# A change to a kernel

A Trainium2 kernel in raw Bass. Each change is traced through the code before it is run; then its result is given, and at the end why.

## The inputs

From the reference program:

~~~python
kernel_name = 'mk_gnn_ffn_d1_gnn_r8_6d8924'
_drawn_inputs = setup_inputs
def setup_inputs(seed: int=0):
    np.random.seed(seed)
    _w = jnp.asarray
    def _rec_inputs():
        import jax
        import jax.numpy as jnp
        _gk = jax.random.key(seed)
        x = -0.0003713 + 1 * jax.random.normal(jax.random.fold_in(_gk, 1), (6250, 256), jnp.float32)
        src = jax.random.randint(jax.random.fold_in(_gk, 2), (200000,), 0, 6250, jnp.int32)
        dst = jax.random.randint(jax.random.fold_in(_gk, 3), (200000,), 0, 6250, jnp.int32)
        _o = jnp.argsort(dst, stable=True)
        src = src[_o]
        dst = dst[_o]
        edge_type_8 = jax.random.randint(jax.random.fold_in(_gk, 12), (200000,), 0, 8, jnp.int32)
        return (x, src, dst, edge_type_8)
    x, src, dst, edge_type_8 = _rec_inputs()
    def _L0_gnn_setup():
        import jax, jax.numpy as jnp
        import numpy as np
        N, E, D, R, L = (6250, 31250, 256, 8, 3)
        key = jax.random.key(seed)
        k = jax.random.split(key, 7)
        scale = 1.0 / np.sqrt(D)
        x = jax.random.normal(k[0], (N, D), dtype=jnp.float32)
        edge_index = jax.random.randint(k[1], (2, E), 0, N, dtype=jnp.int64)
        edge_type = jax.random.randint(k[2], (E,), 0, R, dtype=jnp.int64)
        W_rel = jax.random.normal(k[3], (L, R, D, D), dtype=jnp.float32) * scale
        W_root = jax.random.normal(k[4], (L, D, D), dtype=jnp.float32) * scale
        bias = jax.random.normal(k[5], (L, D), dtype=jnp.float32) * 0.02
        return {'x': x, 'edge_index': edge_index, 'edge_type': edge_type, 'W_rel': W_rel, 'W_root': W_root, 'bias': bias}
    _L0_gnn_all = _L0_gnn_setup()
    _L0_gnn_in = {k: v for k, v in _L0_gnn_all.items() if k in ('W_rel', 'W_root', 'bias')}
    del _L0_gnn_all
    def _L0_ffn_setup():
        import jax, jax.numpy as jnp
        import numpy as np
        EPS = 1e-08
        key = jax.random.key(seed)
        kx, kw, kb = jax.random.split(key, 3)
        B, S, K, N = (64, 512, 256, 256)
        x = jax.random.normal(kx, (B, S, K), dtype=jnp.float32)
        bound_w = np.sqrt(6.0 / K) / np.sqrt(1.0 + 5.0)
        weight = jax.random.uniform(kw, (N, K), dtype=jnp.float32, minval=-bound_w, maxval=bound_w)
        bound_b = 1.0 / np.sqrt(K)
        bias = jax.random.uniform(kb, (N,), dtype=jnp.float32, minval=-bound_b, maxval=bound_b)
        return {'x': x, 'weight': weight, 'bias': bias}
    _L0_ffn_all = _L0_ffn_setup()
    _L0_ffn_in = {k: v for k, v in _L0_ffn_all.items() if k in ('weight', 'bias')}
    del _L0_ffn_all
    return {'x': x, 'src': src, 'dst': dst, 'edge_type_8': edge_type_8, 'L0_gnn_W_rel': _L0_gnn_in['W_rel'], 'L0_gnn_W_root': _L0_gnn_in['W_root'], 'L0_gnn_bias': _L0_gnn_in['bias'], 'L0_ffn_weight': _L0_ffn_in['weight'], 'L0_ffn_bias': _L0_ffn_in['bias']}
def setup_inputs(seed=0):
    import zlib
    import numpy as np
    out = dict(_drawn_inputs(seed))
    spreads = {}
    factors = {'L0_gnn_bias': 8.0, 'L0_ffn_bias': 200.0}
    for name, (base, spread) in spreads.items():
        noise = np.random.default_rng([zlib.crc32(name.encode()), seed]).standard_normal(out[name].shape)
        drawn = base * np.exp(spread * noise) if base else spread * noise
        out[name] = jnp.asarray(drawn.astype(out[name].dtype))
    for name, factor in factors.items():
        out[name] = (out[name] * factor).astype(out[name].dtype)
    return out
~~~

## The kernel

This version passes the check below. Parts that the changes do not touch are left out, as marked.

~~~python
from contextlib import ExitStack
import concourse.bass as bass
from concourse import mybir
N, D, E, R, L = 6250, 256, 200000, 8, 3
P = 128
KH = D // P
TILES = -(-N // P)
LAST_ROWS = N - (TILES - 1) * P
NP_ = TILES * P
CH = 3
TE = CH * P
TPG = 9
GROUPS = -(-E // (TE * TPG))
TRIPLES = GROUPS * TPG
CHUNKS = TRIPLES * CH
WIN = 16
SLOTS = P + WIN
BLOCKS = -(-TRIPLES // P)
FULL_BLOCKS = TRIPLES // P
LAST_TRIPLES = TRIPLES - FULL_BLOCKS * P
FULL_TRIPLES = E // TE
TAIL = E - FULL_TRIPLES * TE
AHEAD = 3
NO_TYPE = 1 << 17
META = 12
XC = 6
XCHUNKS = 8
LN_EPS = 1e-5
LOG_EPS = 1e-8
assert TRIPLES == FULL_TRIPLES + 2 and 0 < TAIL < TE and BLOCKS == FULL_BLOCKS + 1 and TILES == XC * XCHUNKS + 1
assert WIN * R == P and GROUPS > TILES
def gnn_ffn(nc, x, src, dst, etype, w_rel, w_root, gnn_bias, ffn_w, ffn_b, out):
    fp32, bf16 = mybir.dt.float32, mybir.dt.bfloat16
    i32, u32 = mybir.dt.int32, mybir.dt.uint32
    ALU = mybir.AluOpType
    ACT = mybir.ActivationFunctionType
    AX = mybir.AxisListType.X
    DVE = mybir.EngineType.DVE
    ds = bass.ds
    tables = [nc.dram_tensor(f"node_table{i}", [NP_, D], fp32, kind="Internal").ap() for i in range(2)]
    span_dram = nc.dram_tensor("triple_span", [2, BLOCKS * P], fp32, kind="Internal").ap()
    meta_dram = nc.dram_tensor("group_meta", [GROUPS, META], i32, kind="Internal").ap()
    place_dram = nc.dram_tensor("group_place", [GROUPS, 3], fp32, kind="Internal").ap()
    end_dram = nc.dram_tensor("tile_end", [TILES, 1], i32, kind="Internal").ap()
    ctx = ExitStack()
    with ctx:
        def sb(name, shape, dt):
            return ctx.enter_context(nc.sbuf_tensor(name, shape, dt))
        def at(name, shape, dt, base, offset=0):
            return nc.alloc_sbuf_tensor_at(name, shape, dt, offset=base + offset)
        def sem(name):
            return ctx.enter_context(nc.semaphore(name))
# ... lines 53 to 60 left out
        code_f = sb("code_f", [P, BLOCKS, TE], fp32)
        src_raw = at("src_raw", [P, BLOCKS, TE], i32, wrel_at)
        type_raw = at("type_raw", [P, BLOCKS, TE], i32, wrel_at, edge_bytes)
        assert 2 * edge_bytes <= KH * R * D * 4
        src_f = src_raw[:, :, :].bitcast(fp32)
        key_f = dst_raw[:, :, :].bitcast(fp32)
        wroot = sb("wroot", [P, KH, D], fp32)
        bias_bc = sb("bias_bc", [P, L, D], fp32)
        fbias_bc = sb("fbias_bc", [P, D], fp32)
        agg = sb("agg", [P, KH, R, SLOTS], fp32)
        onehot = sb("onehot", [P, AHEAD, CH, P], fp32)
        onehot_x = sb("onehot_x", [P, CH, P], fp32)
        idx = sb("idx", [P, TRIPLES, CH], u32)
# ... lines 74 to 83 left out
        iota_i = sb("iota_i", [P, TILES * R], i32)
        meta_row = sb("meta_row", [1, GROUPS * META], i32)
        end_row = sb("end_row", [1, TILES + 1], i32)
        x_tile = sb("x_tile", [P, D], fp32)
        xT = sb("xT", [P, KH, P], fp32)
        new_x = sb("new_x", [P, D], fp32)
        eps_col = sb("eps_col", [P, 1], fp32)
        zero_col = sb("zero_col", [P, 1], fp32)
        ident = sb("ident", [P, P], fp32)
        ident_bf = sb("ident_bf", [P, P], bf16)
        stats = sb("stats", [P, XC + 1, 6], fp32)
        moments = sb("moments", [P, TILES + 1, 2], fp32)
        shift = sb("shift", [P, TILES, 1], fp32)
# ... lines 97 to 126 left out
        banks = [ctx.enter_context(nc.psum_tensor(f"bank{i}", [P, 512], fp32)) for i in range(8)]
        seg = [banks[i][:, 0:D].rearrange("p (h n) -> p h n", h=KH) for i in range(3)]
        out_ps = banks[3][:, 0:D]
        place_ps = banks[4][:, 0:P]
        extra_ps = banks[5][:, 0:D].rearrange("p (h n) -> p h n", h=KH)
        extra_out = banks[5][:, D:2 * D]
        lns_ps, lns_sign_ps = banks[5][:, 0:D], banks[5][:, D:2 * D]
        xT_ps = banks[6][:, 0:D].rearrange("p (h n) -> p h n", h=KH)
        root_ps = banks[6][:, D:2 * D]
        mag_ps = banks[7][:, 0:D].rearrange("p (h n) -> p h n", h=KH)
        sgn_ps = banks[7][:, D:D + P].bitcast(bf16).rearrange("p (h n) -> p h n", h=KH)
        x_loaded = [sem(f"x_loaded{c}") for c in range(XCHUNKS)]
        src_padded = sem("src_padded")
        edges_padded = sem("edges_padded")
        x_padded = sem("x_padded")
        src_loaded = sem("src_loaded")
# ... lines 143 to 174 left out
        first_stored = sem("first_stored")
        stored = sem("stored")
        rel_loaded = sem("rel_loaded")
        root_loaded = sem("root_loaded")
# ... lines 179 to 189 left out
        x_tile_loaded = sem("x_tile_loaded")
        xT_ps_ready = sem("xT_ps_ready")
        xT_ready = sem("xT_ready")
        root_ready = sem("root_ready")
        root_used = sem("root_used")
        out_ready = sem("out_ready")
        acc_set = sem("acc_set")
        group_done = sem("group_done")
        code_x_ready = sem("code_x_ready")
        onehot_x_ready = sem("onehot_x_ready")
        seg_x_ready = sem("seg_x_ready")
        sums_x_ready = sem("sums_x_ready")
        out_x_ready = sem("out_x_ready")
        acc_x_added = sem("acc_x_added")
        fin_ready = sem("fin_ready")
        dve_mark, act_mark = sem("dve_mark"), sem("act_mark")
        sp_mark, pe_mark = sem("sp_mark"), sem("pe_mark")
# ... lines 207 to 221 left out
        FULL_EDGES = FULL_BLOCKS * P * TE
        REST = FULL_TRIPLES - FULL_BLOCKS * P
        block = ctx.enter_context(nc.Block())
        @block.sync
        def _(sp):
            def load_weights(l):
                for h in range(KH):
                    sp.dma_start(wrel[:, h, :].rearrange("p (r e) -> p r e", r=R),
                                 w_rel[ds(l, 1), :, h * P:(h + 1) * P, :].rearrange("o r p e -> (o p) r e")).then_inc(rel_loaded, 16)
                sp.dma_start(wroot[:, :, :], w_root[ds(l, 1), :, :].rearrange("o (h p) e -> (o p) h e", p=P)).then_inc(root_loaded, 16)
            for c, (lo, hi) in enumerate(x_chunks):
                end = min(hi, TILES - 1)
                sp.dma_start(x_in[:, lo:end, :], x_full[:, lo:end, :]).then_inc(x_loaded[c], 16)
            sp.wait_ge(x_padded, 1)
            sp.dma_start(x_in[0:LAST_ROWS, TILES - 1, :], x[(TILES - 1) * P:N, :]).then_inc(x_loaded[-1], 16)
            sp.wait_ge(edges_padded, 2)
# ... lines 238 to 243 left out
            sp.dma_start(w_raw[:, :, :], ffn_w.rearrange("(h p) k -> p h k", p=P)).then_inc(ffn_loaded, 16)
            sp.dma_start(bias_bc[:, :, :], gnn_bias.unsqueeze(0).to_broadcast([P, L, D])).then_inc(biases_loaded, 16)
            sp.dma_start(fbias_bc[:, :], ffn_b.unsqueeze(0).to_broadcast([P, D])).then_inc(biases_loaded, 16)
            for c, (lo, hi) in enumerate(x_chunks):
                sp.wait_ge(xn_ready, hi)
                sp.dma_start(tables[0][lo * P:hi * P, :].rearrange("(t p) d -> p t d", p=P), x_in[:, lo:hi, :]).then_inc(first_stored, 16)
            sp.wait_ge(span_taken, 1)
            sp.dma_start(span_dram.rearrange("m (b p) -> (m b) p", p=P), span_rows[:, :]).then_inc(span_stored, 16)
            sp.wait_ge(turned, 11)
            load_weights(0)
            sp.wait_ge(span_stored, 16)
            for m in range(2):
                sp.dma_start(span9[:, m, :], span_dram[m, 0:TRIPLES].rearrange("(g k) -> g k", k=TPG)).then_inc(span_loaded, 16)
            sp.wait_ge(meta_ready, 1)
            sp.dma_start(meta_dram, g_meta[:, :]).then_inc(meta_stored, 16)
            sp.dma_start(place_dram, g_place[:, :]).then_inc(meta_stored, 16)
            sp.wait_ge(meta_stored, 16 * 2)
            sp.dma_start(meta_row[:, :], meta_dram.rearrange("g m -> (g m)").unsqueeze(0)).then_inc(meta_loaded, 16)
            sp.dma_start(place_bc[:, :, :], place_dram.unsqueeze(0).to_broadcast([P, GROUPS, 3])).then_inc(place_loaded, 16)
            sp.wait_ge(ends_ready, 1)
            sp.dma_start(end_dram, tile_i[:, :]).then_inc(ends_stored, 16)
            sp.wait_ge(ends_stored, 16)
            sp.dma_start(end_row[0:1, 1:TILES + 1], end_dram.rearrange("t o -> (t o)").unsqueeze(0)).then_inc(ends_loaded, 16)
            for layer in range(L - 1):
                sp.wait_ge(out_ready, (layer + 1) * GROUPS)
                sp.wait_ge(stored, 16 * TILES * (layer + 1) + 16)
                load_weights(layer + 1)
            sp.wait_ge(out_stored, 16 * TILES)
        @block.gpsimd
        def _(pool):
            count = [0]
            def step(ins):
                count[0] += 1
                ins.then_inc(setup, 1)
                pool.wait_ge(setup, count[0])
            def iota_to(to, of, pattern, base, by_partition):
                step(pool.iota(of, pattern=pattern, base=base, channel_multiplier=by_partition))
                step(pool.tensor_copy(to, of))
            pool.memset(src_raw[:, FULL_BLOCKS, :], 0).then_inc(src_padded, 1)
            pool.memset(dst_raw[:, FULL_BLOCKS, :], 0).then_inc(edges_padded, 1)
            pool.memset(type_raw[:, FULL_BLOCKS, :], NO_TYPE).then_inc(edges_padded, 1)
            step(pool.memset(ident[:, :], 1.0))
            step(pool.affine_select(ident[:, :], ident[:, :], pattern=[[1, P]], compare_op=ALU.is_equal,
                                    fill=0.0, base=0, channel_multiplier=-1))
            pool.tensor_copy(ident_bf[:, :], ident[:, :]).then_inc(ident_ready, 1)
            pool.wait_ge(src_loaded, 16 * 5)
            pool.tensor_copy(src_f, src_raw[:, :, :]).then_inc(src_ready, 1)
            iota_to(tile_code[:, :], iota_i[:, :], [[P * R, TILES], [1, R]], 0, 0)
            iota_to(node_code[:, :], iota_i[:, 0:P], [[R, P]], 0, 0)
# ... lines 293 to 298 left out
            pool.sem_inc(iota_ready, 1)
            pool.wait_ge(idx_ready, 1)
            for layer in range(L):
                if layer == 0:
                    pool.wait_ge(first_stored, 16 * XCHUNKS)
                else:
                    pool.wait_ge(stored, 16 * TILES * layer + 16)
                for g in range(GROUPS):
                    for k in range(TPG if g < GROUPS - 1 else TPG - 1):
                        n = layer * TRIPLES + g * TPG + k
                        if k == 2:
                            tile = min(g, TILES - 1)
                            pool.wait_ge(xT_ps_ready, layer * GROUPS + g + 1)
                            pool.dma_start(x_tile[:, :], tables[layer % 2][tile * P:(tile + 1) * P, :]).then_inc(x_tile_loaded, 16)
                        if n >= TPG:
                            pool.wait_ge(onehot_ready, n - TPG + 1 + AHEAD)
                        for j in range(CH):
                            s = (k * CH + j) * D
                            pool.indirect_dma_start(
                                rows[:, s:s + D], None, tables[layer % 2],
# ... lines 319 to 321 left out
        def _(pe):
# ... lines 323 to 325 left out
            def products(to, hot, k):
                for h in range(KH):
                    for j in range(CH):
                        s = (k * CH + j) * D + h * P
                        last = nc.tensor.matmul(to[:, h, :], rows[:, s:s + P], hot[:, j, :], start=(j == 0), stop=(j == CH - 1))
                return last
            def extra_products(layer, k, more):
                with pe.If(more > 0):
                    pe.wait_ge(rel_loaded, 32 * (layer + 1))
                    with pe.Fori(0, more):
                        with pe.Fori(0, R) as r:
                            done = pe.snap(extras, min_val=0, max_val=1 << 20)
                            pe.wait_ge(onehot_x_ready, done + 1)
                            pe.sem_inc(pe_mark, 1)
                            products(extra_ps, onehot_x, k).then_inc(seg_x_ready, 1)
                            pe.wait_ge(sums_x_ready, done + 1)
                            pe.sem_inc(pe_mark, 1)
                            for h in range(KH):
                                last = nc.tensor.matmul(extra_out, sums_x[:, h, :], wrel[:, h, ds(r * D, D)],
                                                        start=(h == 0), stop=(h == KH - 1))
                            last.then_inc(out_x_ready, 1)
                            pe.reg_add(extras, extras, 1)
            def turn(gg):
                pe.wait_ge(x_tile_loaded, gg * 16 + 16)
                pe.wait_ge(root_used, gg + 1)
                pe.sem_inc(pe_mark, 1)
                for h in range(KH):
                    last = nc.tensor.transpose(xT_ps[:, h, :], x_tile[:, h * P:(h + 1) * P], ident[:, :])
                last.then_inc(xT_ps_ready, 1)
            def group(layer, g):
                gg = g + layer * GROUPS
                more = pe.value_load(meta_row[0:1, ds(g * META + (TPG + 2), 1)], min_val=0, max_val=TILES)
                for k in range(TPG):
                    n = g * TPG + (layer * TRIPLES + k)
                    pe.wait_ge(onehot_ready, n + 1)
                    if k < TPG - 1:
                        pe.wait_ge(gathered[k], gg * (16 * CH) + 16 * CH)
                    else:
                        with pe.If(g < GROUPS - 1):
                            pe.wait_ge(gathered[k], g * (16 * CH) + (layer * (GROUPS - 1) * (16 * CH) + 16 * CH))
                            pe.sem_inc(pe_mark, 1)
                    pe.wait_ge(agg_added, n + 1)
                    pe.sem_inc(pe_mark, 1)
                    products(seg[k % 3], onehot[:, k % AHEAD, :, :], k).then_inc(seg_ready, 1)
                    extra_products(layer, k, more)
                    if k == TPG // 2:
                        turn(gg)
                    if k == TPG - 2:
                        pe.wait_ge(root_loaded, 16 * (layer + 1))
                        pe.wait_ge(xT_ready, gg + 1)
                        pe.sem_inc(pe_mark, 1)
                        for h in range(KH):
                            last = nc.tensor.matmul(root_ps, xT[:, h, :], wroot[:, h, :], start=(h == 0), stop=(h == KH - 1))
                        last.then_inc(root_ready, 1)
                pe.wait_ge(rel_loaded, 32 * (layer + 1))
                pe.wait_ge(agg_ready, gg + 1)
                pe.wait_ge(group_done, gg + 1)
                pe.sem_inc(pe_mark, 1)
                for r in range(R):
                    for h in range(KH):
                        last = nc.tensor.matmul(out_ps, agg[:, h, r, 0:P], wrel[:, h, r * D:(r + 1) * D],
                                                start=(r == 0 and h == 0), stop=(r == R - 1 and h == KH - 1))
                last.then_inc(out_ready, 1)
            pe.wait_ge(ident_ready, 1)
            def turn_edges(of, first_bank):
                for j in range(CH):
                    for b in range(FULL_BLOCKS):
                        last = nc.tensor.transpose(banks[first_bank + j][:, b * P:(b + 1) * P], of[:, b, j * P:(j + 1) * P], ident[:, :])
                    last.then_inc(turned, 1)
            def turn_last(of, bank, first):
                for j in range(CH):
                    c = first + j * LAST_TRIPLES
                    last = nc.tensor.transpose(banks[bank][:, c:c + LAST_TRIPLES], of[0:LAST_TRIPLES, FULL_BLOCKS, j * P:(j + 1) * P],
                                               ident[0:LAST_TRIPLES, 0:LAST_TRIPLES])
                return last
# ... lines 401 to 404 left out
            pe.wait_ge(span_ready, 1)
            nc.tensor.transpose(banks[3][0:2 * BLOCKS, 0:P], span[:, :, :].rearrange("p m b -> p (m b)"), ident[:, :]).then_inc(span_turned, 1)
            pe.wait_ge(code_ready, 1)
            turn_edges(code_f[:, :, :], 4)
# ... lines 409 to 416 left out
            for m in range(KH):
                for kh in range(KH):
                    nc.tensor.transpose(banks[m][:, kh * P:(kh + 1) * P], w_raw[:, m, kh * P:(kh + 1) * P], ident[:, :])
                    nc.tensor.transpose(banks[2 + m][:, :].bitcast(bf16)[:, kh * P:(kh + 1) * P],
                                        w_sgn[:, m, kh * P:(kh + 1) * P], ident_bf[:, :])
                last = nc.tensor.matmul(banks[7][:, m * P:(m + 1) * P], ones[:, :], diag[:, m, :], start=True, stop=True)
            last.then_inc(w_transposed, 1)
            pe.wait_ge(w_taken, 1)
            pe.wait_ge(meta_loaded, 16)
            for layer in range(L - 1):
                with pe.Fori(0, GROUPS) as g:
                    group(layer, g)
            pe.wait_ge(ends_loaded, 16)
            with pe.Fori(0, TILES) as t:
                first = pe.value_load(end_row[0:1, ds(t, 1)], min_val=0, max_val=GROUPS)
                end = pe.value_load(end_row[0:1, ds(t + 1, 1)], min_val=0, max_val=GROUPS)
                with pe.If(end > first):
                    with pe.Fori(first, end) as g:
                        group(L - 1, g)
                pe.wait_ge(sgn_ready, t + 1)
                for h in range(KH):
                    nc.tensor.transpose(sgn_ps[:, h, :], sgn[:, h * P:(h + 1) * P], ident_bf[:, :])
                pe.wait_ge(mag_ready, t + 1)
                for h in range(KH):
                    last = nc.tensor.transpose(mag_ps[:, h, :], mag[:, h * P:(h + 1) * P], ident[:, :])
                last.then_inc(mag_transposed, 1)
                pe.wait_ge(magT_ready, t + 1)
                for h in range(KH):
                    nc.tensor.matmul(lns_ps, magT[:, h, :], wT[:, h, :], start=(h == 0), stop=(h == KH - 1))
                pe.wait_ge(sgnT_ready, t + 1)
                for h in range(KH):
                    last = nc.tensor.matmul(lns_sign_ps, sgnT[:, h, :], wsT[:, h, :], start=(h == 0), stop=(h == KH - 1))
                last.then_inc(lns_ready, 1)
        @block.scalar
        def _(act):
            def sums_of(t):
                return acc[:, ds(t, 1), :].rearrange("p o d -> p (o d)")
            act.sem_inc(stored, 16)
# ... lines 455 to 467 left out
            act.wait_ge(span_turned, 1)
            nc.scalar.copy(span_rows[:, :], banks[3][0:2 * BLOCKS, 0:P]).then_inc(span_taken, 1)
            for a, (to, bank) in enumerate(((code, 4), (key, 0))):
                for j in range(CH):
# ... lines 472 to 476 left out
            for a, to in enumerate((code, key)):
                cols = banks[7][:, a * CH * LAST_TRIPLES:(a + 1) * CH * LAST_TRIPLES]
                nc.scalar.copy(to[:, FULL_BLOCKS * P:TRIPLES, :], cols.rearrange("p (j t) -> p t j", j=CH)).then_inc(keys_taken, 1)
            act.wait_ge(biases_loaded, 32)
            act.wait_ge(first_stored, 16 * XCHUNKS)
            nc.scalar.copy(acc[:, :, :], bias_bc[:, 0:1, :].to_broadcast([P, TILES + 1, D])).then_inc(acc_set, 1)
            act.wait_ge(w_transposed, 1)
            for m in range(KH):
                nc.scalar.copy(wT[:, :, m * P:(m + 1) * P], banks[m][:, 0:D].rearrange("p (h n) -> p h n", h=KH))
                nc.scalar.copy(wsT[:, :, m * P:(m + 1) * P],
                               banks[2 + m][:, :].bitcast(bf16)[:, 0:D].rearrange("p (h n) -> p h n", h=KH))
            nc.scalar.copy(wmax_bc[:, :], banks[7][:, 0:D]).then_inc(w_taken, 1)
            act.wait_ge(ends_loaded, 16)
            def group(layer, g):
                gg = g + layer * GROUPS
                act.wait_ge(xT_ps_ready, gg + 2)
                act.sem_inc(act_mark, 1)
                nc.scalar.copy(xT[:, :, :], xT_ps).then_inc(xT_ready, 1)
                act.wait_ge(out_ready, gg + 1)
                act.sem_inc(act_mark, 1)
                nc.scalar.copy(agg[:, :, :, :].rearrange("p h r s -> p (h r s)"),
                               zero_col[:, :].to_broadcast([P, KH * R * SLOTS])).then_inc(agg_zeroed, 1)
            def groups_of(layer, t):
                first = act.value_load(end_row[0:1, ds(t, 1)], min_val=0, max_val=GROUPS)
                end = act.value_load(end_row[0:1, ds(t + 1, 1)], min_val=0, max_val=GROUPS)
                with act.If(end > first):
                    with act.Fori(first, end) as g:
                        group(layer, g)
                return end
            for layer in range(L - 1):
                with act.Fori(0, TILES) as t:
                    done = t + layer * TILES
                    end = groups_of(layer, t)
                    act.wait_ge(group_done, end + (layer * GROUPS + 1))
                    act.wait_ge(stored, done * 16 + 16)
                    act.sem_inc(act_mark, 1)
                    nc.scalar.activation(new_x[:, :], sums_of(t), ACT.Relu).then_inc(fin_ready, 1)
                    act.wait_ge(fin_ready, done + 1)
                    act.sem_inc(act_mark, 1)
                    nc.scalar.copy(sums_of(t), bias_bc[:, layer + 1, :]).then_inc(acc_set, 1)
                    act.dma_start(tables[(layer + 1) % 2][ds(t * P, P), :], new_x[:, :]).then_inc(stored, 16)
            act.dma_start(xres[:, :], x[0:P, :]).then_inc(x_res_loaded, 16)
            with act.Fori(0, TILES) as t:
                groups_of(L - 1, t)
                act.wait_ge(var_ready, t + (XCHUNKS + 1))
                nc.scalar.activation(moments[:, TILES, 1:2], moments[:, TILES, 1:2], ACT.Sqrt, bias=eps_col[:, :]).then_inc(std_ready, 1)
                act.wait_ge(z_ready, t + 1)
                nc.scalar.activation(sgn[:, :], z[:, :], ACT.Sign).then_inc(sgn_ready, 1)
                act.wait_ge(mag_transposed, t + 1)
                nc.scalar.copy(magT[:, :, :], mag_ps).then_inc(magT_ready, 1)
                nc.scalar.copy(sgnT[:, :, :], sgn_ps).then_inc(sgnT_ready, 1)
                act.wait_ge(lns_ready, t + 1)
                nc.scalar.activation(osgn[:, :], lns_sign_ps, ACT.Sign).then_inc(osgn_ready, 1)
                act.wait_ge(out_done, t + 1)
                act.sem_inc(act_mark, 1)
                with act.If(t < TILES - 1):
                    row = nc.s_assert_within(t * P, 0, (TILES - 2) * P, skip_runtime_bounds_check_because="the branch is taken for the full tiles alone")
                    act.dma_start(out[ds(row, P), :], res[:, :]).then_inc(out_stored, 16)
                with act.Else():
                    act.dma_start(out[(TILES - 1) * P:N, :], res[0:LAST_ROWS, :]).then_inc(out_stored, 16)
                act.wait_ge(out_stored, t * 16 + 16)
                act.sem_inc(act_mark, 1)
                with act.If(t < TILES - 2):
                    row = nc.s_assert_within(t * P + P, P, (TILES - 2) * P, skip_runtime_bounds_check_because="the branch is taken where a full tile follows")
                    act.dma_start(xres[:, :], x[ds(row, P), :]).then_inc(x_res_loaded, 16)
                with act.Else():
                    act.dma_start(xres[0:LAST_ROWS, :], x[(TILES - 1) * P:N, :]).then_inc(x_res_loaded, 16)
# ... lines 544 to 546 left out
        def _(dve):
            def sums_of(t):
                return acc[:, ds(t, 1), :].rearrange("p o d -> p (o d)")
            steps = [0]
            def chained(ins):
                steps[0] += 1
                ins.then_inc(prep_step, 1)
                dve.wait_ge(prep_step, steps[0])
            nc.vector.memset(x_in[:, TILES - 1, :], 0.0).then_inc(x_padded, 1)
            nc.vector.memset(eps_col[:, :], LN_EPS)
            nc.vector.memset(zero_col[:, :], 0.0)
            nc.vector.memset(end_row[0:1, 0:1], 0)
            dve.sem_inc(agg_added, 3)
            dve.sem_inc(root_used, 1)
            dve.sem_inc(group_done, 1)
            def statistics(c):
                lo, hi = x_chunks[c]
                dve.wait_ge(x_loaded[c], 32 if c == XCHUNKS - 1 else 16)
                for t in range(lo, hi):
                    last = nc.vector.bn_stats(stats[:, t - lo, :], x_in[:, t, :])
                last.then_inc(stats_ready, 1)
                dve.wait_ge(stats_ready, c + 1)
                for t in range(lo, hi):
                    last = nc.vector.bn_aggr(moments[:, t, :], stats[:, t - lo, :])
                last.then_inc(var_ready, 1)
            def scales(c):
                lo, hi = x_chunks[c]
                dve.wait_ge(std_ready, c + 1)
                nc.vector.reciprocal(moments[:, lo:hi, 1:2], moments[:, lo:hi, 1:2]).then_inc(inv_ready, 1)
                dve.wait_ge(inv_ready, c + 1)
                nc.vector.scalar_tensor_tensor(shift[:, lo:hi, :], moments[:, lo:hi, 0:1], -1.0, moments[:, lo:hi, 1:2],
                                               ALU.mult, ALU.mult).then_inc(shift_ready, 1)
# ... lines 579 to 639 left out
            def make_onehot(g, k):
                return nc.vector.tensor_tensor(
                    onehot[:, k % AHEAD, :, :], place_ps.unsqueeze(1).to_broadcast([P, CH, P]),
                    key[:, ds(g * TPG + k, 1), :].rearrange("p o c -> p (o c)").unsqueeze(2).to_broadcast([P, CH, P]),
                    ALU.is_equal)
# ... lines 645 to 658 left out
            def extra_tiles(layer, g, k, first, more):
                gg = g + layer * GROUPS
                with dve.If(more > 0):
                    dve.wait_ge(group_done, gg + 1)
                    dve.sem_inc(dve_mark, 1)
                    with dve.Fori(0, more) as i:
                        tile = nc.s_assert_within(first + i, 0, TILES - 1, skip_runtime_bounds_check_because="the group's greatest destination lies in the last of these tiles")
                        with dve.Fori(0, R) as r:
                            done = dve.snap(extras, min_val=0, max_val=1 << 20)
                            nc.vector.tensor_scalar(code_x[:, :], code[:, ds(g * TPG + k, 1), :].rearrange("p o c -> p (o c)"),
                                                    tile_code[:, ds(tile * R + r, 1)], None, ALU.subtract).then_inc(code_x_ready, 1)
                            dve.wait_ge(code_x_ready, done + 1)
                            dve.sem_inc(dve_mark, 1)
                            nc.vector.tensor_tensor(onehot_x[:, :, :], node_code[:, :].unsqueeze(1).to_broadcast([P, CH, P]),
                                                    code_x[:, :].unsqueeze(2).to_broadcast([P, CH, P]), ALU.is_equal).then_inc(onehot_x_ready, 1)
                            dve.wait_ge(seg_x_ready, done + 1)
                            dve.sem_inc(dve_mark, 1)
                            nc.vector.tensor_copy(sums_x[:, :, :], extra_ps).then_inc(sums_x_ready, 1)
                            dve.wait_ge(out_x_ready, done + 1)
                            dve.sem_inc(dve_mark, 1)
                            nc.vector.tensor_tensor(sums_of(tile), extra_out, sums_of(tile), ALU.add).then_inc(acc_x_added, 1)
                            dve.wait_ge(acc_x_added, done + 1)
                            dve.sem_inc(dve_mark, 1)
                            dve.reg_add(extras, extras, 1)
            def group(layer, g):
                gg = g + layer * GROUPS
                _, places = nc.values_load_multi_w_load_instructions(
                    meta_row[0:1, ds(g * META, TPG)], engines=[DVE], min_val=0, max_val=P - 1,
                    skip_runtime_bounds_check_because="each was masked to a place in a tile")
                root = dve.value_load(meta_row[0:1, ds(g * META + TPG, 1)], min_val=0, max_val=TILES)
                first = dve.value_load(meta_row[0:1, ds(g * META + (TPG + 1), 1)], min_val=0, max_val=TILES - 1)
                more = dve.value_load(meta_row[0:1, ds(g * META + (TPG + 2), 1)], min_val=0, max_val=TILES)
                dve.wait_ge(agg_zeroed, gg + 1)
                dve.sem_inc(dve_mark, 1)
                for k in range(TPG):
                    n = g * TPG + (layer * TRIPLES + k)
                    dve.wait_ge(seg_ready, n + 1)
                    dve.wait_ge(agg_added, n + 3)
                    dve.sem_inc(dve_mark, 1)
                    window = agg[:, :, :, ds(places[k], WIN)]
                    nc.vector.tensor_tensor(window, seg[k % 3].rearrange("p h (r w) -> p h r w", r=R), window, ALU.add).then_inc(agg_added, 1)
                    extra_tiles(layer, g, k, first, more)
                    make_onehot(g, k + AHEAD).then_inc(onehot_ready, 1)
                dve.wait_ge(agg_added, g * TPG + (layer * TRIPLES + TPG + 3))
                dve.sem_inc(dve_mark, 1)
                nc.vector.tensor_tensor(agg[:, :, :, 0:WIN], agg[:, :, :, 0:WIN], agg[:, :, :, P:SLOTS], ALU.add).then_inc(agg_ready, 1)
                dve.wait_ge(root_ready, gg + 1)
                dve.wait_ge(group_done, gg + 1)
                dve.sem_inc(dve_mark, 1)
                nc.vector.tensor_tensor(sums_of(root), root_ps, sums_of(root), ALU.add).then_inc(root_used, 1)
                dve.wait_ge(out_ready, gg + 1)
                dve.wait_ge(root_used, gg + 2)
                dve.sem_inc(dve_mark, 1)
                nc.vector.scalar_tensor_tensor(sums_of(first), out_ps, in_first[:, ds(g, 1)], sums_of(first), ALU.mult, ALU.add)
                nc.vector.scalar_tensor_tensor(sums_of(first + 1), out_ps, in_second[:, ds(g, 1)], sums_of(first + 1),
                                               ALU.mult, ALU.add).then_inc(group_done, 1)
            def groups_of(layer, t):
                start = dve.value_load(end_row[0:1, ds(t, 1)], min_val=0, max_val=GROUPS)
                end = dve.value_load(end_row[0:1, ds(t + 1, 1)], min_val=0, max_val=GROUPS)
                with dve.If(end > start):
                    with dve.Fori(start, end) as g:
                        group(layer, g)
                return end
            for layer in range(L - 1):
                dve.wait_ge(acc_set, layer * TILES + 1)
                with dve.Fori(0, TILES) as t:
                    groups_of(layer, t)
            dve.wait_ge(acc_set, (L - 1) * TILES + 1)
            def link(t, k, ins):
                ins.then_inc(dve_step, 1)
                dve.wait_ge(dve_step, t * 7 + (k + 1))
            with dve.Fori(0, TILES) as t:
# ... lines 731 to 733 left out
                dve.sem_inc(dve_mark, 1)
                nc.vector.scalar_tensor_tensor(x1[:, :], sums_of(t), 0.0, xres[:, :], ALU.max, ALU.add).then_inc(x1_ready, 1)
                dve.wait_ge(x1_ready, t + 1)
                nc.vector.bn_stats(stats[:, 0, :], x1[:, :]).then_inc(stats_ready, 1)
# ... lines 738 to 756 left out
_INS = ["x", "src", "dst", "edge_type_8", "L0_gnn_W_rel", "L0_gnn_W_root", "L0_gnn_bias", "L0_ffn_weight", "L0_ffn_bias"]
_OUTS = [((N, D), "float32")]
def kernel(**inputs):
# ... lines 760 to 765 left out
    for name in _INS:
        a = _np.ascontiguousarray(inputs[name])
        arrays[f"in_{name}_dram"] = a
        args.append(nc.dram_tensor(f"in_{name}_dram", a.shape, _mybir.dt.from_np(a.dtype), kind="ExternalInput").ap())
    for i, (shape, dtype) in enumerate(_OUTS):
        dt = _mybir.dt.from_np(_np.dtype(dtype))
        args.append(nc.dram_tensor(f"out_{i}_dram", shape, dt, kind="ExternalOutput").ap())
# ... lines 773 to 777 left out
~~~

## The check

Each version is built for the chip and then run in the instruction-level simulator with its race detector on. The run must end, and the outputs must be finite and agree with the reference within bounds. A version can fail by a data race, a semaphore race, a deadlock, NaN or inf, wrong values, a read of memory that it has not written, or a refusal by the build. The simulator fills memory that was never written with NaN and refuses most reads of bytes that still belong to an earlier tile.

## Change 1, to the kernel above

~~~diff
--- before.py
+++ after.py
@@ -64,7 +64,7 @@
         assert 2 * edge_bytes <= KH * R * D * 4
         src_f = src_raw[:, :, :].bitcast(fp32)
         key_f = dst_raw[:, :, :].bitcast(fp32)
-        wroot = sb("wroot", [P, KH, D], fp32)
+        wroot = sb("wroot", [P, L, KH, D], fp32)
         bias_bc = sb("bias_bc", [P, L, D], fp32)
         fbias_bc = sb("fbias_bc", [P, D], fp32)
         agg = sb("agg", [P, KH, R, SLOTS], fp32)
@@ -87,6 +87,8 @@
         x_tile = sb("x_tile", [P, D], fp32)
         xT = sb("xT", [P, KH, P], fp32)
         new_x = sb("new_x", [P, D], fp32)
+        nextT = sb("nextT", [P, KH, P], fp32)
+        one_row = sb("one_row", [1, P], fp32)
         eps_col = sb("eps_col", [P, 1], fp32)
         zero_col = sb("zero_col", [P, 1], fp32)
         ident = sb("ident", [P, P], fp32)
@@ -133,6 +135,8 @@
         lns_ps, lns_sign_ps = banks[5][:, 0:D], banks[5][:, D:2 * D]
         xT_ps = banks[6][:, 0:D].rearrange("p (h n) -> p h n", h=KH)
         root_ps = banks[6][:, D:2 * D]
+        nextT_ps = banks[7][:, 0:D].rearrange("p (h n) -> p h n", h=KH)
+        next_ps = banks[7][:, D:2 * D]
         mag_ps = banks[7][:, 0:D].rearrange("p (h n) -> p h n", h=KH)
         sgn_ps = banks[7][:, D:D + P].bitcast(bf16).rearrange("p (h n) -> p h n", h=KH)
         x_loaded = [sem(f"x_loaded{c}") for c in range(XCHUNKS)]
@@ -194,6 +198,9 @@
         root_used = sem("root_used")
         out_ready = sem("out_ready")
         acc_set = sem("acc_set")
+        nextT_ps_ready = sem("nextT_ps_ready")
+        nextT_ready = sem("nextT_ready")
+        next_ready = sem("next_ready")
         group_done = sem("group_done")
         code_x_ready = sem("code_x_ready")
         onehot_x_ready = sem("onehot_x_ready")
@@ -228,7 +235,6 @@
                 for h in range(KH):
                     sp.dma_start(wrel[:, h, :].rearrange("p (r e) -> p r e", r=R),
                                  w_rel[ds(l, 1), :, h * P:(h + 1) * P, :].rearrange("o r p e -> (o p) r e")).then_inc(rel_loaded, 16)
-                sp.dma_start(wroot[:, :, :], w_root[ds(l, 1), :, :].rearrange("o (h p) e -> (o p) h e", p=P)).then_inc(root_loaded, 16)
             for c, (lo, hi) in enumerate(x_chunks):
                 end = min(hi, TILES - 1)
                 sp.dma_start(x_in[:, lo:end, :], x_full[:, lo:end, :]).then_inc(x_loaded[c], 16)
@@ -251,6 +257,8 @@
             sp.dma_start(span_dram.rearrange("m (b p) -> (m b) p", p=P), span_rows[:, :]).then_inc(span_stored, 16)
             sp.wait_ge(turned, 11)
             load_weights(0)
+            for l in range(L):
+                sp.dma_start(wroot[:, l, :, :], w_root[ds(l, 1), :, :].rearrange("o (h p) e -> (o p) h e", p=P)).then_inc(root_loaded, 16)
             sp.wait_ge(span_stored, 16)
             for m in range(2):
                 sp.dma_start(span9[:, m, :], span_dram[m, 0:TRIPLES].rearrange("(g k) -> g k", k=TPG)).then_inc(span_loaded, 16)
@@ -264,6 +272,15 @@
             sp.dma_start(end_dram, tile_i[:, :]).then_inc(ends_stored, 16)
             sp.wait_ge(ends_stored, 16)
             sp.dma_start(end_row[0:1, 1:TILES + 1], end_dram.rearrange("t o -> (t o)").unsqueeze(0)).then_inc(ends_loaded, 16)
+            sp.wait_ge(first_stored, 16 * XCHUNKS)
+            def load_tile(g, tile):
+                sp.wait_ge(xT_ps_ready, g + 1)
+                sp.sem_inc(sp_mark, 1)
+                sp.dma_start(x_tile[:, :], tables[0][ds(tile * P, P), :]).then_inc(x_tile_loaded, 16)
+            with sp.Fori(0, TILES) as g:
+                load_tile(g, g)
+            with sp.Fori(TILES, GROUPS) as g:
+                load_tile(g, TILES - 1)
             for layer in range(L - 1):
                 sp.wait_ge(out_ready, (layer + 1) * GROUPS)
                 sp.wait_ge(stored, 16 * TILES * (layer + 1) + 16)
@@ -306,10 +323,6 @@
                 for g in range(GROUPS):
                     for k in range(TPG if g < GROUPS - 1 else TPG - 1):
                         n = layer * TRIPLES + g * TPG + k
-                        if k == 2:
-                            tile = min(g, TILES - 1)
-                            pool.wait_ge(xT_ps_ready, layer * GROUPS + g + 1)
-                            pool.dma_start(x_tile[:, :], tables[layer % 2][tile * P:(tile + 1) * P, :]).then_inc(x_tile_loaded, 16)
                         if n >= TPG:
                             pool.wait_ge(onehot_ready, n - TPG + 1 + AHEAD)
                         for j in range(CH):
@@ -368,14 +381,14 @@
                     pe.sem_inc(pe_mark, 1)
                     products(seg[k % 3], onehot[:, k % AHEAD, :, :], k).then_inc(seg_ready, 1)
                     extra_products(layer, k, more)
-                    if k == TPG // 2:
+                    if layer == 0 and k == TPG // 2:
                         turn(gg)
-                    if k == TPG - 2:
-                        pe.wait_ge(root_loaded, 16 * (layer + 1))
+                    if layer == 0 and k == TPG - 2:
+                        pe.wait_ge(root_loaded, 16 * L)
                         pe.wait_ge(xT_ready, gg + 1)
                         pe.sem_inc(pe_mark, 1)
                         for h in range(KH):
-                            last = nc.tensor.matmul(root_ps, xT[:, h, :], wroot[:, h, :], start=(h == 0), stop=(h == KH - 1))
+                            last = nc.tensor.matmul(root_ps, xT[:, h, :], wroot[:, 0, h, :], start=(h == 0), stop=(h == KH - 1))
                         last.then_inc(root_ready, 1)
                 pe.wait_ge(rel_loaded, 32 * (layer + 1))
                 pe.wait_ge(agg_ready, gg + 1)
@@ -423,16 +436,35 @@
             last.then_inc(w_transposed, 1)
             pe.wait_ge(w_taken, 1)
             pe.wait_ge(meta_loaded, 16)
-            for layer in range(L - 1):
-                with pe.Fori(0, GROUPS) as g:
-                    group(layer, g)
             pe.wait_ge(ends_loaded, 16)
-            with pe.Fori(0, TILES) as t:
+            def groups_of(layer, t):
                 first = pe.value_load(end_row[0:1, ds(t, 1)], min_val=0, max_val=GROUPS)
                 end = pe.value_load(end_row[0:1, ds(t + 1, 1)], min_val=0, max_val=GROUPS)
                 with pe.If(end > first):
                     with pe.Fori(first, end) as g:
-                        group(L - 1, g)
+                        group(layer, g)
+            def next_root(layer, done):
+                pe.wait_ge(fin_ready, done + 1)
+                pe.wait_ge(acc_set, done + 1)
+                pe.sem_inc(pe_mark, 1)
+                for h in range(KH):
+                    last = nc.tensor.transpose(nextT_ps[:, h, :], new_x[:, h * P:(h + 1) * P], ident[:, :])
+                last.then_inc(nextT_ps_ready, 1)
+                pe.wait_ge(nextT_ready, done + 1)
+                pe.sem_inc(pe_mark, 1)
+                nc.tensor.matmul(next_ps, one_row[:, :], bias_bc[0:1, layer + 1, :], start=True, stop=False)
+                for h in range(KH):
+                    last = nc.tensor.matmul(next_ps, nextT[:, h, :], wroot[:, layer + 1, h, :], start=False, stop=(h == KH - 1))
+                last.then_inc(next_ready, 1)
+            for layer in range(L - 1):
+                with pe.Fori(0, TILES) as t:
+                    groups_of(layer, t)
+                    with pe.If(t > 0):
+                        next_root(layer, t + (layer * TILES - 1))
+                    pe.sem_inc(pe_mark, 1)
+                next_root(layer, layer * TILES + TILES - 1)
+            with pe.Fori(0, TILES) as t:
+                groups_of(L - 1, t)
                 pe.wait_ge(sgn_ready, t + 1)
                 for h in range(KH):
                     nc.tensor.transpose(sgn_ps[:, h, :], sgn[:, h * P:(h + 1) * P], ident_bf[:, :])
@@ -489,9 +521,10 @@
             act.wait_ge(ends_loaded, 16)
             def group(layer, g):
                 gg = g + layer * GROUPS
-                act.wait_ge(xT_ps_ready, gg + 2)
-                act.sem_inc(act_mark, 1)
-                nc.scalar.copy(xT[:, :, :], xT_ps).then_inc(xT_ready, 1)
+                if layer == 0:
+                    act.wait_ge(xT_ps_ready, gg + 2)
+                    act.sem_inc(act_mark, 1)
+                    nc.scalar.copy(xT[:, :, :], xT_ps).then_inc(xT_ready, 1)
                 act.wait_ge(out_ready, gg + 1)
                 act.sem_inc(act_mark, 1)
                 nc.scalar.copy(agg[:, :, :, :].rearrange("p h r s -> p (h r s)"),
@@ -503,18 +536,33 @@
                     with act.Fori(first, end) as g:
                         group(layer, g)
                 return end
+            def turned_tile(done):
+                act.wait_ge(nextT_ps_ready, done + 1)
+                act.sem_inc(act_mark, 1)
+                nc.scalar.copy(nextT[:, :, :], nextT_ps).then_inc(nextT_ready, 1)
+            def next_sums(t, done):
+                act.wait_ge(next_ready, done + 1)
+                act.sem_inc(act_mark, 1)
+                nc.scalar.copy(sums_of(t), next_ps).then_inc(acc_set, 1)
             for layer in range(L - 1):
                 with act.Fori(0, TILES) as t:
                     done = t + layer * TILES
                     end = groups_of(layer, t)
+                    with act.If(t > 0):
+                        turned_tile(t + (layer * TILES - 1))
                     act.wait_ge(group_done, end + (layer * GROUPS + 1))
                     act.wait_ge(stored, done * 16 + 16)
                     act.sem_inc(act_mark, 1)
                     nc.scalar.activation(new_x[:, :], sums_of(t), ACT.Relu).then_inc(fin_ready, 1)
                     act.wait_ge(fin_ready, done + 1)
                     act.sem_inc(act_mark, 1)
-                    nc.scalar.copy(sums_of(t), bias_bc[:, layer + 1, :]).then_inc(acc_set, 1)
                     act.dma_start(tables[(layer + 1) % 2][ds(t * P, P), :], new_x[:, :]).then_inc(stored, 16)
+                    with act.If(t > 0):
+                        before = nc.s_assert_within(t - 1, 0, TILES - 2, skip_runtime_bounds_check_because="the branch is taken for tiles that have one in front")
+                        next_sums(before, t + (layer * TILES - 1))
+                    act.sem_inc(act_mark, 1)
+                turned_tile(layer * TILES + TILES - 1)
+                next_sums(TILES - 1, layer * TILES + TILES - 1)
             act.dma_start(xres[:, :], x[0:P, :]).then_inc(x_res_loaded, 16)
             with act.Fori(0, TILES) as t:
                 groups_of(L - 1, t)
@@ -555,6 +603,7 @@
             nc.vector.memset(x_in[:, TILES - 1, :], 0.0).then_inc(x_padded, 1)
             nc.vector.memset(eps_col[:, :], LN_EPS)
             nc.vector.memset(zero_col[:, :], 0.0)
+            nc.vector.memset(one_row[:, :], 1.0)
             nc.vector.memset(end_row[0:1, 0:1], 0)
             dve.sem_inc(agg_added, 3)
             dve.sem_inc(root_used, 1)
@@ -685,7 +734,8 @@
                 _, places = nc.values_load_multi_w_load_instructions(
                     meta_row[0:1, ds(g * META, TPG)], engines=[DVE], min_val=0, max_val=P - 1,
                     skip_runtime_bounds_check_because="each was masked to a place in a tile")
-                root = dve.value_load(meta_row[0:1, ds(g * META + TPG, 1)], min_val=0, max_val=TILES)
+                if layer == 0:
+                    root = dve.value_load(meta_row[0:1, ds(g * META + TPG, 1)], min_val=0, max_val=TILES)
                 first = dve.value_load(meta_row[0:1, ds(g * META + (TPG + 1), 1)], min_val=0, max_val=TILES - 1)
                 more = dve.value_load(meta_row[0:1, ds(g * META + (TPG + 2), 1)], min_val=0, max_val=TILES)
                 dve.wait_ge(agg_zeroed, gg + 1)
@@ -702,12 +752,13 @@
                 dve.wait_ge(agg_added, g * TPG + (layer * TRIPLES + TPG + 3))
                 dve.sem_inc(dve_mark, 1)
                 nc.vector.tensor_tensor(agg[:, :, :, 0:WIN], agg[:, :, :, 0:WIN], agg[:, :, :, P:SLOTS], ALU.add).then_inc(agg_ready, 1)
-                dve.wait_ge(root_ready, gg + 1)
                 dve.wait_ge(group_done, gg + 1)
-                dve.sem_inc(dve_mark, 1)
-                nc.vector.tensor_tensor(sums_of(root), root_ps, sums_of(root), ALU.add).then_inc(root_used, 1)
+                if layer == 0:
+                    dve.wait_ge(root_ready, gg + 1)
+                    dve.sem_inc(dve_mark, 1)
+                    nc.vector.tensor_tensor(sums_of(root), root_ps, sums_of(root), ALU.add).then_inc(root_used, 1)
+                    dve.wait_ge(root_used, gg + 2)
                 dve.wait_ge(out_ready, gg + 1)
-                dve.wait_ge(root_used, gg + 2)
                 dve.sem_inc(dve_mark, 1)
                 nc.vector.scalar_tensor_tensor(sums_of(first), out_ps, in_first[:, ds(g, 1)], sums_of(first), ALU.mult, ALU.add)
                 nc.vector.scalar_tensor_tensor(sums_of(first + 1), out_ps, in_second[:, ds(g, 1)], sums_of(first + 1),
~~~

### Trace

1. Hunks in order.
- `wroot` becomes `[P, L, KH, D]`.
- New SBUF `nextT` and `one_row`.
- New PSUM views `nextT_ps` and `next_ps`, both in bank 7.
- Three new semaphores: `nextT_ps_ready`, `nextT_ready`, `next_ready`.
- `load_weights` loses the root load. SP issues three root loads once, on `root_loaded`.
- SP gains two loops that load `x_tile` from `tables[0]`; the Pool loads of it go.
- PE: `turn` and the root product stay for layer 0 only. Groups are walked per tile through `end_row`, and `next_root` is added.
- ACT: the `xT` copy runs in layer 0 only. `turned_tile` and `next_sums` are added, and the bias reset of `acc` goes.
- DVE: memset of `one_row`; the root load and add run in layer 0 only.

2. Numbers. TILES = 49, GROUPS = 58, TRIPLES = 522. `wroot` grows by 4096 bytes per partition, `nextT` takes 1024 and `one_row` 512, so growth is 5632 bytes. The full total cannot be formed from the printed lines. ACT waits for `first_stored` before it fills `acc`, which suggests that `acc` shares space with `x_in`. Space stays a small residual risk.

3. Root loads. Three DMAs share `root_loaded`, and PE waits `16 * L` = 48, the full sum, so no partial count can pass. That wait is in layer 0 at `k == TPG - 2`, ahead of the root product there. Does `next_root` read `wroot[:, layer + 1]` before a wait? It waits for `fin_ready`, which needs `group_done` of tile 0's groups, and with a group run PE has already waited for 48. If tile 0 had no group, `fin_ready` could come early. However, each tile needs its root from layer 0 before it is finished, and `next_root` for tile 0 follows `groups_of(0, 1)`. Nothing overwrites `wroot` later, so dropping the per-layer load leaves no stale slice.

4. `x_tile` on SP. Trip g waits `xT_ps_ready >= g + 1`, as Pool did in layer 0. ACT waits `gg + 2` for turn g, so the semaphore begins at 1 by a line left out. Trip 0 therefore goes at once; trip 1 goes after turn 0 has read `x_tile`; trip 57 waits 58, after turn 56. PE waits `gg * 16 + 16`. The loops cover tiles 0..48, then tile 48 for g = 49..57, equal to `min(g, TILES - 1)`. The table is ready by `first_stored` at 16 * 8. Could SP block others? Its metadata and ends transfers are issued before the loops, and `load_weights(1)` needs all of layer 0 anyway. No cycle.

5. Pool loses its `xT_ps_ready` wait. Did that guard `rows`? The gather for n still waits `onehot_ready >= n - TPG + 1 + AHEAD`. DVE raises that only after `seg_ready` of triple n - 9 and after its extra products, so the slot has been read.

6. PE group order. Previously it ran g = 0..57; now it runs first..end per tile, like ACT and DVE, which already walk every layer or tile by `end_row`. PE waits for `ends_loaded` first, and the ends are produced ahead of all groups, since ACT also waits for them before its groups. `end_row[0]` is written by an early DVE memset, and PE has since waited for work such as `code_ready` and the chain behind `w_taken`.

7. The handshake in layer 0. ACT iteration 0: groups, Relu into `new_x`, `fin_ready` = 1, store. PE iteration 0: groups only. At t = 1, PE runs groups and then `next_root(0)`: `fin_ready >= 1` and `acc_set >= 1` (initial fill). It transposes; ACT, after its groups, waits `nextT_ps_ready >= 1`, copies `nextT`, then waits `group_done`, does Relu(1), stores, and waits `next_ready >= 1` before writing `sums_of(0)`, `acc_set` = 2. At t = 25, `next_root(24)` needs `fin_ready >= 25` and `acc_set >= 25`; 1 plus the copies for tiles 0..23 gives exactly 25. At the tail, done = 48 needs `acc_set >= 49`, met by 1 + 48. The final copy gives 50 = `TILES + 1`, what DVE awaits for layer 1. In layer 1 done runs 49..97 and `acc_set` ends at 99 = `(L - 1) * TILES + 1`.

8. Is there a cycle? PE after groups of t needs Relu(t - 1), which needs groups below end[t - 1], already issued by PE. ACT in its groups of t needs only PE and DVE group work. `next_sums(t - 1)` needs `next_root(t - 1)`, whose inputs ACT has supplied by `turned_tile`. DVE needs `agg_zeroed`, raised in ACT's groups. No edge points back.

9. Overwrites. `new_x` for tile t is written after `turned_tile(t - 1)`, whose wait shows that the transposes have read it, and after `stored` shows that the DMA has. `nextT` is rewritten only after `next_ready` of the previous tile, when PE has read it. `next_ps` is rewritten after `acc_set`, when ACT has copied it.

10. Bank 7 collisions. The Trainium skill's PSUM page treats two engines in one bank and quadrant as an error even at disjoint columns. PE's transposes wait for the previous `next_ps` copy through `acc_set`; PE's matmuls wait for the `nextT_ps` copy through `nextT_ready`; ACT reads only after PE's last instruction of each batch. Before the loops, `w_taken` closes the `wmax_bc` read. Afterwards, the `sgn_ps` transposes wait for `sgn_ready`, raised by ACT later than its last copy. Closed.

11. Accumulation. The bias matmul has `start=True`, clearing the bank's written-bits, and the two root matmuls add to it. The cleared `nextT_ps` columns have been copied and are never added onto. The Trainium skill's PSUM page says that first_mm clears bits, not data. Operands: `one_row` [1, 128] and `bias_bc[0:1, layer + 1, :]` [1, 256], both fp32 at partition 0, output [128, 256]: legal. `one_row` is memset at the start of DVE, and the bias is covered by ACT's `biases_loaded` wait; both reach PE through `fin_ready`. The full product is bias plus x times root, what the removed path summed.

12. Late reset of `sums_of(t - 1)`. Can DVE still touch it? Groups past end[t - 1] did not in the passing kernel either, where the reset came even earlier, right after Relu under the same `group_done` wait. The next layer's adds wait for all 49 resets. Tile TILES is a dump.

13. DVE without root in layers 1 and 2. Its sum updates still wait for `group_done` of the previous group and `out_ready`; extra adds are awaited by `acc_x_added`. `root_used` ends at 59 and is waited on only in layer 0. `root` is used only where it is loaded.

14. Tables. Layer 1 writes `tables[0]`; SP's reads of it ended with PE's waits in layer 0. Layer 0 writes `tables[1]`, which SP never reads. The index `t - 1` lies in 0..47 under the branch.

15. Nothing found fails. The riskiest access is the reuse of bank 7 and `new_x` across tiles, closed by `pe.wait_ge(acc_set, done + 1)` and by ACT's wait for `nextT_ps_ready` before Relu. What remains is unseen allocation and builder detail. The forecast is a pass.

Verdict before the run: it passes the check (chance of passing: 86 in 100).

### Result

The version passed the check. It also gave the right result on a Trainium2 chip.

## Why change 1 passed

A near version failed with a data race:

~~~text
PsumBankConflict: PSUM bank conflict (core 0): Activation READ(bank7) and the earlier PE WRITE(bank7) both use PSUM bank 7, partitions 0-31, and nothing orders them: the earlier instruction is PE instruction #281 and engine Activation is only synchronized with PE instructions through #280.
Prior Instruction I-16550 :  PE Matmult out=[dt.float32@bank7_set+256:[[512, 128], [1, 256]]] in=[dt.float32@bias_bc_set+256:[[768, 1], [1, 256]], dt.float32@one_row_set:[[128, 1], [1, 128]]] start_tensor_calc=True stop_tensor_calc=False tile_size=(32, 128) tile_position=(0, 0) 
[cut]
~~~

From that version to this one:

~~~diff
--- before.py
+++ after.py
@@ -451,7 +451,7 @@
                     last = nc.tensor.transpose(nextT_ps[:, h, :], new_x[:, h * P:(h + 1) * P], ident[:, :])
                 last.then_inc(nextT_ps_ready, 1)
-                nc.tensor.matmul(next_ps, one_row[:, :], bias_bc[0:1, layer + 1, :], start=True, stop=False)
                 pe.wait_ge(nextT_ready, done + 1)
                 pe.sem_inc(pe_mark, 1)
+                nc.tensor.matmul(next_ps, one_row[:, :], bias_bc[0:1, layer + 1, :], start=True, stop=False)
                 for h in range(KH):
                     last = nc.tensor.matmul(next_ps, nextT[:, h, :], wroot[:, layer + 1, h, :], start=False, stop=(h == KH - 1))
~~~

The easiest place to break is bank 7. `nextT_ps` takes its columns 0 to 255 and `next_ps` its columns 256 to 511. After the transposes raise `nextT_ps_ready`, ACT copies `nextT_ps` out, and PE must leave the whole bank alone until that copy ends. The line that ensures this is `pe.wait_ge(nextT_ready, done + 1)`, which stands before the bias matmul.

The near version issued that matmul above the wait. The message shows it as PE #281, writing `bank7_set+256` from `one_row_set` and `bias_bc_set+256`. ACT was synchronized only through #280, likely the last transpose, which raises `nextT_ps_ready`. ACT's READ(bank7) is likely `nc.scalar.copy(nextT[:, :, :], nextT_ps)`. The columns are disjoint, yet the pair is refused. The rule is in both the message and the Trainium skill's PSUM page: two engines must be ordered by bank and 32-partition quadrant, not by address. That page measured collisions on trn2 at disjoint columns too; the near version on a chip is not run.

The other direction is closed by `pe.wait_ge(acc_set, done + 1)`. The next transposes follow ACT's copy of `next_ps`, because `acc_set` starts at 1 and gains one per tile. All three PE products then follow the `nextT` copy, and ACT reads `next_ps` only after `next_ready`.

The trace in hindsight. The forecast was right. Step 10 decided it: it names bank 7, applies the disjoint-column rule, and closes the very pair of the near version with `nextT_ready`. Step 7's `acc_set` counts (25 before tile 24, 49 before tile 48, 99 at the end of layer 1) recompute correctly. The pass settles step 2's doubt about space, since the build fitted the added 5632 bytes. Steps 4 and 6 rested on left-out lines: the initial 1 in `xT_ps_ready` and the chain behind `w_taken`. Step 2's sharing of `acc` with `x_in`, step 3's case of a tile without a group, and step 12's "Tile TILES is a dump" were inferences.

To carry over. When a change puts two PSUM results in different columns of one bank and quadrant, check that every PE write to the bank, even one whose operands are ready early, stands after the wait for the other engine's read of that bank, or that this read itself waits for the write.
